# A change to a kernel

A Trainium2 kernel in raw Bass. Each change is traced through the code before it is run; then its result is given, and at the end why.

## The inputs

The reference program's inputs, by name, type and shape:

~~~text
x: float32 [64, 64, 1024]
itok_B_3_7: int32 [64]
itok_B_4_50: int32 [64]
L0_cond_A: float32 [8, 1024, 16]
L0_cond_B: float32 [8, 16, 1024]
L0_ffn_W_base: float32 [1024, 1024]
L0_ffn_b_base: float32 [1024]
L0_ffn_lora_A: float32 [16, 8, 1024]
L0_ffn_lora_B: float32 [16, 1024, 8]
L0_ffn_router_W: float32 [16, 1024]
L0_ffn_router_b: float32 [16]
L0_ffn_domain_prior: float32 [16]
L0_ffn_active: int32 [4]
L1_cond_A: float32 [64, 1024, 16]
L1_cond_B: float32 [64, 16, 1024]
L1_ffn_W: float32 [1024, 1024]
L1_ffn_b: float32 [1024]
L1_ffn_A: float32 [4, 8, 1024]
L1_ffn_Bm: float32 [4, 1024, 8]
L1_ffn_Wr: float32 [4, 1024]
~~~

## The kernel

This version passes the check below. Parts that the changes do not touch are left out, as marked.

~~~python
from contextlib import ExitStack
import concourse.bass as bass
from concourse import mybir
F32 = mybir.dt.float32
F32R = mybir.dt.float32r
BF16 = mybir.dt.bfloat16
I32 = mybir.dt.int32
ALU = mybir.AluOpType
ACT = mybir.ActivationFunctionType
AX = mybir.AxisListType
P = 128
D = 1024
KT = D // P
SEQS = 64
LEN = 64
RANK = 16
GROUP = 8
STEPS = SEQS // GROUP
TOK = GROUP * LEN
HALF = TOK // 2
HSEQ = GROUP // 2
HR_ = HSEQ * RANK
ADAPT0 = 8
EXP = 4
ER = 8
LR = EXP * ER
FC = EXP * (ER + 1)
HC = P + LR + 2
CH = 4
KC = KT // CH
TT = TOK // P
# ... lines 32 to 34 left out
WIDE = D + FC
WIDE_PARTS = ((slice(0, 384), 0), (slice(768, WIDE), 1), (slice(384, 768), 2))
F_PART = 1
F_AT = D - 768
QUARTERS = (2, 3, 0, 1)
EPS = 1e-12
L1ROWS = (slice(0, HR_), slice(HR_, P))
L0ROWS = (slice(HR_, P), slice(0, HR_))
E0ROWS = (slice(HR_, HR_ + LR), slice(0, LR))
E1ROWS = (slice(HR_ + LR, P), slice(LR, 2 * LR))
def two_layer_adapter_lora(nc, x_in, id0_row, all_ids, a0, b0_tab, ab1_tab, w0, w1, exp0, exp0_rows,
                           exp1_in, exp1_rows, bias, identity, marks, out):
    with ExitStack() as ctx:
        def sb(name, shape, dt=F32):
            return ctx.enter_context(nc.sbuf_tensor(name, shape, dt))
        def split(name, shape):
            return sb(name + "_hi", shape, F32R), sb(name + "_lo", shape, F32R)
        def sem(name):
# ... lines 53 to 75 stand in the diff
        sel = sb("sel", [P, 2, P], F32R)
        hsb = sb("hsb", [P, 2, P])
        hb = hsb[:, 1, LR:LR + 1]
        hts = tuple(t[:, 0:P] for t in c0s)
        hls = split("hls", [P, 2, P])
        f0s = sb("f0s", [P, 2, FC], F32R)
        f1s = sb("f1s", [P, 2, 2, FC], F32R)
        lp = sb("lp", [P, TT * P + HR_])
        lg = sb("lg", [P, TT, EXP])
        mx = sb("mx", [P, TT])
        ex = sb("ex", [P, TT, EXP])
        rs = sb("rs", [P, 2, TT])
        ident = sb("ident", [P, P])
        mark = sb("mark", [P, HALF + P], BF16)
        mask = mark[:, 0:HALF].rearrange("p (a t) -> p a t", a=1).to_broadcast([P, 2, HALF])
        adapter_of = mark[:, HALF:]
        idi = sb("idi", [P, 2, STEPS], I32)
        idf = sb("idf", [P, 2, STEPS])
        ids = sb("ids", [1, 2 * SEQS + EXP], I32)
        cb = sb("cb", [P, 2, EXP])
        bia = sb("bia", [P, 2, KT])
        bsum = sb("bsum", [P, KT])
# ... lines 98 to 115 stand in the diff
            sem(n) for n in ("ids_in", "ident_in", "marks_in", "exp0_in", "exp1_in", "rows_in", "a0_in"))
        w0_in = [sem(f"w0_in{i}") for i in range(KT)]
        w1_in = [sem(f"w1_in{i}") for i in range(KT)]
        x_in_sem = [sem(f"x_in{i}") for i in range(CH)]
        x0_in = [sem(f"x0_in{i}") for i in range(CH)]
# ... lines 121 to 132 stand in the diff
        b_hi, b_lo, a_hi, a_lo = (sem(n) for n in ("b_hi", "b_lo", "a_hi", "a_lo"))
        cm_done, c0_hi, c0_lo, sel_built, sel_done = (
            sem(n) for n in ("cm_done", "c0_hi", "c0_lo", "sel_built", "sel_done"))
        k1_hi, k1_lo, h_done, h_sum, h_copied, ht_done, ht_hi, ht_lo = (
            sem(n) for n in ("k1_hi", "k1_lo", "h_done", "h_sum", "h_copied", "ht_done", "ht_hi", "ht_lo"))
        m1_done, m1_hi, m1_lo, f1_lo = (sem(n) for n in ("m1_done", "m1_hi", "m1_lo", "f1_lo"))
        z_done, sm_step, exp_done, alpha_done, l_done, t_done, l_hi, l_lo = (
            sem(n) for n in ("z_done", "sm_step", "exp_done", "alpha_done", "l_done", "t_done", "l_hi", "l_lo"))
        z_sum, q_done, qm_done, c1_done, c1_hi, c1_lo = (
            sem(n) for n in ("z_sum", "q_done", "qm_done", "c1_done", "c1_hi", "c1_lo"))
        d_done, d_out = sem("d_done"), sem("d_out")
# ... lines 144 to 157 left out
        a_raw = abraw[:, :, 1, :].rearrange("p b (k r) -> p b k r", k=KT)
        def result_banks(last):
            return ps_d + [ps_p, ps_h] if last else ps_d
        def after_step(eng, signal, count):
            if not (isinstance(count, int) and count == 0):
                eng.wait_ge(signal, count)
        @block.sync
        def _(sp):
            def load_x(g, par, i):
                sp.dma_start(xraw[par][:, KC * i:KC * (i + 1), :],
                             x_in[bass.ds(g, 1), :, KC * i:KC * (i + 1), :]
                             .rearrange("a p k t -> p (a k) t")).then_inc(x_in_sem[i], 16)
            def values(first, count, limit):
                return nc.values_load_multi_w_load_instructions(
                    ids[0:1, bass.ds(first, count)], (mybir.EngineType.SP,), min_val=0, max_val=limit - 1)[1]
            def pick(g):
                return tuple(zip(values(g * GROUP, GROUP, ADAPT0), values(g * GROUP + SEQS, GROUP, SEQS)))
            def gather(picks, seqs):
                for b in seqs:
                    n0, n1 = picks[b]
                    sp.dma_start(b0raw[:, b, :],
                                 b0_tab[bass.ds(n0, 1)].rearrange("a p n -> p (a n)")).then_inc(gathered, 16)
                    sp.dma_start(abraw[:, b, :, :].rearrange("p a n -> p (a n)"),
# ... lines 181 to 212 stand in the diff
            def body(g, par, last):
                ahead = not (isinstance(g, int) and g >= STEPS - 2)
                if ahead:
                    picks = pick(g + 2)
                    sp.wait_ge(a_lo, g + 2)
                    gather(picks, range(GROUP))
                for i in range(CH):
                    sp.wait_ge(d_out, KT * g + KC * (i + 1))
                    sp.dma_start(out[bass.ds(g, 1), :, KC * i:KC * (i + 1), :]
                                 .rearrange("a p k t -> p (a k) t"),
                                 xraw[par][:, KC * i:KC * (i + 1), :]).then_inc(stored[i], 16)
                    if ahead and i > 0:
                        sp.wait_ge(stored[i - 1], 16 * g + 16)
                        load_x(g + 2, par, i - 1)
                if ahead:
                    sp.wait_ge(stored[CH - 1], 16 * g + 16)
                    load_x(g + 2, par, CH - 1)
            steps(sp, body, 3)
            for i in range(CH):
                sp.wait_ge(stored[i], 16 * STEPS)
        @block.tensor
        def _(pe):
            def product(acc, left, right, first=True, final=True):
                (lh, ll), (rh, rl) = left, right
                pe.matmul(acc, lh, rh, start=first, stop=False, skip_group_check=True)
                pe.matmul(acc, lh, rl, start=False, stop=False, skip_group_check=True)
                return pe.matmul(acc, ll, rh, start=False, stop=final, skip_group_check=True)
            def stacked(acc, high, low, right, first=True, final=True):
                n = right.shape[-1]
                pe.matmul(acc, high, right.rearrange("p a n -> p (a n)"), start=first, stop=False,
                          skip_group_check=True)
                return pe.matmul(acc[:, 0:n], low, right[:, 0, :], start=False, stop=final,
                                 skip_group_check=True)
            def part(pair, *index):
                return tuple(t[index] for t in pair)
            ALL = slice(None)
            def wide_product(n, adapters, weights, k):
                cols, at = WIDE_PARTS[n]
# ... lines 251 to 304 stand in the diff
                    high, low = (t[:, k, 1:3, :].rearrange("p a n -> p (a n)") for t in bst)
# ... lines 306 to 327 stand in the diff
                def route(layer, coefs, weights):
                    for j in range(TT):
                        if layer == 1 and j % 2 == 0:
                            pe.wait_ge(c1_lo, 2 * g + j // 2 + 1)
                        high, low = part(coefs, ALL, slice(j * P, (j + 1) * P))
                        mm = stacked(ps_z[:, j * 2 * FC:(j + 1) * 2 * FC], high, low,
                                     weights[:, j // 2, :, :] if layer else weights[:])
                    mm.then_inc(z_done, 1)
                def turn():
                    for j in range(TT):
                        at = j * P + (j // 2) * HR_
# ... lines 339 to 355 stand in the diff
                turn()
                wide(2, range(KT // 2, KT))
                product(ps_s[:], part(hts, ALL, ALL), part(k1, ALL, ALL), True, False)
                pe.wait_ge(l_lo, 4 * g + 2)
                for half in range(2):
                    cols = slice(half * HALF, (half + 1) * HALF)
                    mm = product(ps_s[:, cols], part(hls, ALL, half, ALL), part(k2, ALL, cols), False, True)
                mm.then_inc(q_done, 1)
                banks = result_banks(last)
                def from_layer0(m):
                    product(banks[m % len(banks)][:], part(m0s, ALL, slice(m * P, (m + 1) * P)), part(k1, ALL, ALL),
# ... lines 367 to 387 left out
                for m in range(KT):
                    if m >= len(banks):
                        pe.wait_ge(d_out, KT * g + (m + 1 - len(banks)))
                        from_layer0(m)
                    for half in range(2):
                        cols = slice(half * HALF, (half + 1) * HALF)
                        mm = product(banks[m % len(banks)][:, cols], part(m1x, ALL, half, slice(m * P, (m + 1) * P)),
                                     part(k2, ALL, cols), False, True)
                    mm.then_inc(d_done, 1)
            steps(pe, body)
        @block.scalar
        def _(act):
            def copy(dst, src):
                return act.activation(dst, src, ACT.Copy)
# ... lines 402 to 413 stand in the diff
                act.wait_ge(gathered, 16 * 2 * GROUP * (g + 1))
                for q in QUARTERS:
                    copy(b_quarter(bst[0], q), b_raw(q)).then_inc(b_hi, 1)
            def split_a(g):
                act.wait_ge(gathered, 16 * 2 * GROUP * (g + 1))
                copy(a1s[0][:].rearrange("p k (b r) -> p b k r", b=GROUP), a_raw).then_inc(a_hi, 1)
            def h_and_k1(g):
                act.wait_ge(h_sum, 2 * g + 2)
                copy(hsb[:, 1, HR_:HR_ + LR], hsb[:, 1, 0:LR]).then_inc(h_copied, 1)
                act.wait_ge(sel_done, g + 1)
                copy(k1[0][:], ps_s[:]).then_inc(k1_hi, 1)
# ... lines 425 to 482 stand in the diff
                if not first:
                    h_and_k1(g)
                if not last and not first:
                    split_b(g + 1)
                def wide_high(n):
                    cols, at = WIDE_PARTS[n]
                    width = min(cols.stop, D) - cols.start
                    act.wait_ge(m1_done, 3 * g + n + 1)
                    for half in range(2):
                        if n == F_PART:
                            copy(f1s[L1ROWS[half], half, 0, :], ps_d[at][L1ROWS[half], F_AT:F_AT + FC])
                        copy(m1x[0][L1ROWS[half], half, cols.start:cols.start + width],
                             ps_d[at][L1ROWS[half], 0:width]).then_inc(m1_hi, 1)
                def coef_high(layer):
                    act.wait_ge(t_done, 2 * g + layer + 1)
                    for half in range(2):
                        rows, cols = (E0ROWS, E1ROWS)[layer][half], slice(half * HALF, (half + 1) * HALF)
                        copy(k2[0][rows, cols], ps_t[rows, cols]).then_inc(l_hi, 1)
# ... lines 501 to 539 left out
        def _(dve):
            def low(dst, whole, high):
                return dve.tensor_tensor(dst, whole, high.bitcast(F32), ALU.subtract)
            def masked(g):
                dve.wait_ge(x_used, 2 * CH * (g + 1))
                dve.tensor_tensor(cm[:].rearrange("p (a t) -> p a t", a=2),
                                  ps_p[:].rearrange("p (a t) -> p a t", a=2), mask, ALU.mult).then_inc(cm_done, 1)
            def select(g):
                after_step(dve, sel_done, g)
                for half in range(2):
                    dve.tensor_scalar(sel[:, half, :], adapter_of, idf[:, half, bass.ds(g, 1)], None,
                                      ALU.is_equal).then_inc(sel_built, 1)
            def h_to_sbuf(g):
                whole = hsb[:].rearrange("p a n -> p (a n)")
                dve.wait_ge(h_done, g + 1)
                for half in range(2):
                    dve.tensor_reduce(whole[L1ROWS[half], 0:HC],
                                      ps_h[L1ROWS[1 - half], 0:2 * HC].rearrange("p (a n) -> p n a", a=2),
                                      AX.X, ALU.add).then_inc(h_sum, 1)
            def k1_low(g):
                dve.wait_ge(k1_hi, g + 1)
                low(k1[1][:], ps_s[:], k1[0][:]).then_inc(k1_lo, 1)
            def c0_low(g):
                dve.wait_ge(c0_hi, g + 1)
                low(c0s[1][:], cm[:], c0s[0][:]).then_inc(c0_lo, 1)
            def split_b(g):
                for n, q in enumerate(QUARTERS):
                    dve.wait_ge(b_hi, 4 * g + n + 1)
                    low(b_quarter(bst[1], q), b_raw(q), b_quarter(bst[0], q)).then_inc(b_lo, 1)
            def split_first_x(chunks):
                for i in chunks:
                    dve.wait_ge(x_hi, CH + i + 1)
                    low(xs[1][:, KC * i:KC * (i + 1), :], xraw[0][:, KC * i:KC * (i + 1), HALF:],
                        xs[0][:, KC * i:KC * (i + 1), :]).then_inc(x_first_lo, 1)
            def split_x_odd(g, par, chunks):
                for i in chunks:
                    dve.wait_ge(x_hi, 2 * CH * g + CH + i + 1)
                    low(xs[1][:, KC * i:KC * (i + 1), :], xraw[par][:, KC * i:KC * (i + 1), HALF:],
                        xs[0][:, KC * i:KC * (i + 1), :]).then_inc(x_lo_dve, 1)
            for t in (*hls, f1s, *k2):
# ... lines 580 to 654 stand in the diff
                if not first:
                    h_to_sbuf(g)
                    k1_low(g)
                if not last and not first:
                    split_b(g + 1)
                def wide_low(n):
                    cols, at = WIDE_PARTS[n]
                    width = min(cols.stop, D) - cols.start
                    to = slice(cols.start, cols.start + width)
                    for half in range(2):
                        dve.wait_ge(m1_hi, 6 * g + 2 * n + half + 1)
                        low(m1x[1][L1ROWS[half], half, to], ps_d[at][L1ROWS[half], 0:width],
                            m1x[0][L1ROWS[half], half, to]).then_inc(m1_lo, 1)
# ... lines 668 to 670 left out
                def coef_low(layer):
                    for half in range(2):
                        rows, cols = (E0ROWS, E1ROWS)[layer][half], slice(half * HALF, (half + 1) * HALF)
                        dve.wait_ge(l_hi, 4 * g + 2 * layer + half + 1)
                        low(k2[1][rows, cols], ps_t[rows, cols], k2[0][rows, cols]).then_inc(l_lo, 1)
                def softmax(layer):
                    at = 9 * g + (4 if layer else 0)
# ... lines 678 to 696 left out
                    dve.tensor_reduce(rs[:, 0, :], ex[:], AX.X, ALU.add).then_inc(sm_step, 1)
                    dve.wait_ge(sm_step, at + 4)
                    dve.reciprocal(rs[:, 1, :], rs[:, 0, :]).then_inc(sm_step, 1)
                    dve.wait_ge(sm_step, at + 5)
# ... lines 701 to 704 left out
                    dve.wait_ge(alpha_done, 2 * g + layer + 1)
                    to = lp[:, HR_:HR_ + TT * P].rearrange("p (j e r) -> p j e r", j=TT, r=ER)[
                        :, :, layer * EXP:(layer + 1) * EXP, :]
                    dve.tensor_tensor(to, zs[:, :, :, 0:ER],
                                      lg[:].rearrange("p j (e a) -> p j e a", a=1)
                                      .to_broadcast([P, TT, EXP, ER]), ALU.mult).then_inc(l_done, 1)
                wide_low(0)
                dve.wait_ge(ht_hi, 3 * g + 3)
                low(hts[1][:], ps_t[:, 0:P], hts[0][:])
                for half in range(2):
# ... lines 715 to 722 stand in the diff
                if first:
                    split_b(g + 1)
                dve.wait_ge(q_done, g + 1)
                for half in range(2):
                    cols = slice(half * HALF, (half + 1) * HALF)
                    dve.scalar_tensor_tensor(out=ps_s[:, cols], in0=ps_s[:, cols], scalar=hb,
                                             in1=mark[:, 0:HALF], op0=ALU.add, op1=ALU.mult
                                             ).then_inc(qm_done, 1)
                    dve.wait_ge(qm_done, 2 * g + half + 1)
                    dve.tensor_tensor(cm[:, cols], cm[:, cols], ps_s[:, cols], ALU.add).then_inc(c1_done, 1)
                for half in range(2):
                    cols = slice(half * HALF, (half + 1) * HALF)
# ... lines 735 to 747 left out
                banks = result_banks(last)
                for m in range(KT):
                    dve.wait_ge(d_done, KT * g + m + 1)
                    dve.scalar_tensor_tensor(out=xraw[par][:, m, :], in0=banks[m % len(banks)][:],
                                             scalar=bsum[:, m:m + 1], in1=xraw[par][:, m, :],
                                             op0=ALU.add, op1=ALU.add).then_inc(d_out, 1)
# ... lines 754 to 759 left out
        def _(pool):
            def low(dst, whole, high):
                return pool.tensor_tensor(dst, whole, high.bitcast(F32), ALU.subtract)
            def split_x(g, par, half, chunks):
                for i in chunks:
                    pool.wait_ge(x_hi, 2 * CH * g + CH * half + i + 1)
                    low(xs[1][:, KC * i:KC * (i + 1), :],
                        xraw[par][:, KC * i:KC * (i + 1), half * HALF:(half + 1) * HALF],
                        xs[0][:, KC * i:KC * (i + 1), :]).then_inc(x_lo, 1)
            def split_a(g):
                pool.wait_ge(a_hi, g + 1)
# ... lines 771 to 788 stand in the diff
                    split_x(g + 1, 1 - par, 1, (0, 2))
                    split_a(g + 1)
            steps(pool, body)
def kernel(x, itok_B_3_7, itok_B_4_50, L0_cond_A, L0_cond_B, L0_ffn_W_base, L0_ffn_b_base, L0_ffn_lora_A,
           L0_ffn_lora_B, L0_ffn_router_W, L0_ffn_router_b, L0_ffn_domain_prior, L0_ffn_active, L1_cond_A,
           L1_cond_B, L1_ffn_W, L1_ffn_b, L1_ffn_A, L1_ffn_Bm, L1_ffn_Wr):
    import numpy as np
    import concourse.bacc as bacc
    from concourse.bass_utils import run_bass_kernel_spmd
    x, id0, id1, A0, B0, W0, b0, EA, EB, RW, Rb, prior, active, A1, B1, W1, b1, LA, LB, WR = (
# ... lines 799 to 829 left out
        "exp1_in": tiles(np.concatenate([LA, WR[:, None, :]], axis=1)).transpose(2, 3, 0, 1).reshape(P, -1),
        "exp1_rows": LB.transpose(0, 2, 1).reshape(LR, D),
        "bias": tiles(np.stack([b0, b1])).transpose(1, 0, 2),
# ... lines 833 to 846 left out
~~~

## The check

Each version is built for the chip and then run in the instruction-level simulator with its race detector on. The run must end, and the outputs must be finite and agree with the reference within bounds. A version can fail by a data race, a semaphore race, a deadlock, NaN or inf, wrong values, a read of memory that it has not written, or a refusal by the build. The simulator fills memory that was never written with NaN and refuses most reads of bytes that still belong to an earlier tile. The race detector takes semaphore waits and drains, with what follows from them, as order. Queue order serves between TensorE's matmuls and transposes, except in the row-tile case below; on another engine it does not order a compute instruction's write after an earlier compute instruction's read, whatever the distance. It also counts as data races, when nothing orders them, two engines on one PSUM bank and 32-partition quadrant, reads included; two matmuls from different row tiles of one tiling mode into one bank and quadrant; and two Pool instructions in which different Q7 cores both read or both write the same 16 partitions, the cores being counted from each operand's start partition. A wait on an engine's compute instruction covers its earlier compute instructions. Most reads of SBUF or PSUM bytes last written under another tensor's name are refused, padding included.

## Change 1, to the kernel above

~~~diff
--- before.py
+++ after.py
@@ -53,23 +53,32 @@
             return ctx.enter_context(nc.semaphore(name))
         def bank(name):
             return ctx.enter_context(nc.psum_tensor(name, [P, 512], F32))
-        xraw = [sb(f"xraw{i}", [P, KT, TOK]) for i in range(2)]
-        slots = [t[:, KC * i:KC * (i + 1), :].rearrange("p k t -> p (k t)") for t in xraw for i in range(CH)]
+        xraw0 = sb("xraw0", [P, KT, TOK])
+        xraw1_at = nc.sbuf_base
+        xraw = [xraw0, sb("xraw1", [P, KT, TOK])]
+        x_second = tuple(nc.alloc_sbuf_tensor_at(f"x_second_{n}", [P, KT, HALF], F32R,
+                                                 offset=xraw1_at + i * KT * HALF * 4)
+                         for i, n in enumerate(("hi", "lo")))
         xs = split("xs", [P, KT, HALF])
         abraw = sb("abraw", [P, GROUP, 2, SLOT])
         b0raw = sb("b0raw", [P, GROUP, SLOT])
         bst = split("bst", [P, KT, 4, HR_])
+        a1s_at = nc.sbuf_base
         a1s = split("a1s", [P, KT, GROUP * RANK])
+        w1s_hi_at = nc.sbuf_base
         w1s_hi = sb("w1s_hi", [P, KT, WIDE], F32R)
         w1s_at = nc.sbuf_base
         w1s = (w1s_hi, sb("w1s_lo", [P, KT, WIDE], F32R))
+        a0_plain = nc.alloc_sbuf_tensor_at("a0_plain", [P, KT, ADAPT0 * RANK], F32, offset=a1s_at)
+        w0_plain = nc.alloc_sbuf_tensor_at("w0_plain", [P, KT, WIDE], F32, offset=w1s_hi_at)
         w1_plain = nc.alloc_sbuf_tensor_at("w1_plain", [P, KT, WIDE], F32, offset=w1s_at)
         m0s = split("m0s", [P, D])
         hr = sb("hr", [P, KT, 2, HC], F32R)
-        m1x = split("m1x", [P, 2, D])
-        k1_at = nc.sbuf_base
+        m1x_hi = sb("m1x_hi", [P, 2, D], F32R)
+        m1x_lo_at = nc.sbuf_base
+        m1x = (m1x_hi, sb("m1x_lo", [P, 2, D], F32R))
+        rows_plain = nc.alloc_sbuf_tensor_at("rows_plain", [P, D], F32, offset=m1x_lo_at)
         k1 = split("k1", [P, TOK])
-        k1_plain = nc.alloc_sbuf_tensor_at("k1_plain", [P, D], F32, offset=k1_at)
         k2 = split("k2", [P, TOK])
         c0s = split("c0s", [P, TOK])
         cm = sb("cm", [P, TOK])
@@ -98,18 +107,15 @@
         hr_hi, hr_lo = hr[:, :, 0, :], hr[:, :, 1, :]
         exp1_hi, exp1_lo = (w[:, :, D:WIDE] for w in w1s)
         zs = hsb[:].rearrange("p a n -> p (a n)")[:, 0:TT * FC].rearrange("p (j e c) -> p j e c", j=TT, e=EXP)
-        a0raw = b0raw[:].rearrange("p b n -> p (b n)")
-        w0raw = slots
-        m0f = rows_raw = k1_plain[:]
+        a0raw = a0_plain[:].rearrange("p k n -> p (k n)")
+        w0raw = [w0_plain[:, k, 0:D] for k in range(KT)]
+        rows_raw = rows_plain[:]
         w1raw = [w1_plain[:, k, 0:D] for k in range(KT)]
         exp0_raw = lp[:, 0:EXP * PACK].rearrange("p (e n) -> p e n", e=EXP)
         exp0_zl = exp0_raw[:, :, 0:KT * (ER + 1)].rearrange("p e (k c) -> p e k c", k=KT)
         exp0_cols = exp0_raw[:, :, KT * (ER + 1):PACK - 2].rearrange("p e (k r) -> p e k r", k=KT)
         exp0_routerb, exp0_prior = exp0_raw[:, :, PACK - 2], exp0_raw[:, :, PACK - 1]
-        exp0s = (exp1_hi, exp1_lo)
         exp1_raw = cm[:, 0:KT * FC].rearrange("p (k c) -> p k c", c=FC)
-        a0s = a1s
-        w0s = w1s
         ps_p, ps_s, ps_z, ps_h, ps_t = (bank(n) for n in ("ps_p", "ps_s", "ps_z", "ps_h", "ps_t"))
         ps_d = [bank(f"ps_d{i}") for i in range(3)]
         ids_in, ident_in, marks_in, exp0_in, exp1_sem, rows_in, a0_in = (
@@ -121,12 +127,10 @@
         gathered = sem("gathered")
         stored = [sem(f"stored{i}") for i in range(CH)]
         init_done = sem("init_done")
-        a0_hi, a0_lo, small_hi, small_lo, rows_hi, rows_lo = (
-            sem(n) for n in ("a0_hi", "a0_lo", "small_hi", "small_lo", "rows_hi", "rows_lo"))
-        w0_hi, w0_lo, w0_used, w1_hi, w1_lo = (
-            sem(n) for n in ("w0_hi", "w0_lo", "w0_used", "w1_hi", "w1_lo"))
-        m0_done, m0_hi, m0_copy, m0_lo, m0t_done, m0t_hi, m0t_lo = (
-            sem(n) for n in ("m0_done", "m0_hi", "m0_copy", "m0_lo", "m0t_done", "m0t_hi", "m0t_lo"))
+        small_hi, small_lo, rows_hi, rows_lo, w1_hi, w1_lo = (
+            sem(n) for n in ("small_hi", "small_lo", "rows_hi", "rows_lo", "w1_hi", "w1_lo"))
+        m0_done, m0_hi, m0_lo, m0t_done, m0t_copied = (
+            sem(n) for n in ("m0_done", "m0_hi", "m0_lo", "m0t_done", "m0t_copied"))
         x_first_lo = sem("x_first_lo")
         bias_step, ln_done = sem("bias_step"), sem("ln_done")
         x_hi, x_lo, x_lo_dve, x_used = (sem(n) for n in ("x_hi", "x_lo", "x_lo_dve", "x_used"))
@@ -181,32 +185,16 @@
                                  ab1_tab[bass.ds(n1, 1)].rearrange("a p n -> p (a n)")).then_inc(gathered, 16)
             sp.dma_start(ids[:], all_ids).then_inc(ids_in, 16)
             sp.dma_start(a0raw, a0).then_inc(a0_in, 16)
-            for k in range(4):
+            for k in range(KT):
                 sp.dma_start(w0raw[k], w0[k]).then_inc(w0_in[k], 16)
             sp.wait_ge(ids_in, 16)
-            experts = values(2 * SEQS, EXP, 16)
-            for e, n in enumerate(experts):
-                sp.dma_start(exp0_raw[:, e, :], exp0[bass.ds(n, 1)].rearrange("a p n -> p (a n)")
-                             ).then_inc(exp0_in, 16)
-            picks = pick(0)
-            sp.wait_ge(a0_lo, 1)
-            gather(picks, range(GROUP))
+            gather(pick(0), range(GROUP))
             for k in range(KT):
-                if k < KT - 1:
-                    sp.wait_ge(w0_used, k + 1)
-                else:
-                    sp.wait_ge(m0_done, 1)
                 sp.dma_start(w1raw[k], w1[k]).then_inc(w1_in[k], 16)
-            sp.wait_ge(m0t_done, 1)
-            for e, n in enumerate(experts):
-                r0 = E0ROWS[0].start + e * ER
-                sp.dma_start(rows_raw[r0:r0 + ER, :],
-                             exp0_rows[bass.ds(n, 1)].rearrange("a r o -> (a r) o")).then_inc(rows_in, 16)
-            sp.dma_start(rows_raw[E1ROWS[0], :], exp1_rows).then_inc(rows_in, 16)
+            picks = pick(1)
+            sp.wait_ge(x_used, 2 * CH)
             for i in range(CH):
-                sp.wait_ge(w0_lo, CH + i + 1)
                 load_x(1, 1, i)
-            picks = pick(1)
             sp.wait_ge(b_lo, 4)
             sp.wait_ge(a_lo, 1)
             gather(picks, range(GROUP))
@@ -251,54 +239,56 @@
                 return product(ps_d[at][:, 0:cols.stop - cols.start], part(adapters, ALL, k, ALL),
                                part(weights, ALL, k, cols), k == 0, k == KT - 1)
             def project(g, half):
+                first = isinstance(g, int) and g == 0
+                source = x_second if first and half == 1 else xs
                 pe.wait_ge(b_lo, 4 * g + 2 * half + 2)
                 if half == 0:
                     after_step(pe, cm_done, g)
                 for kc in range(CH):
-                    if isinstance(g, int) and g == 0:
-                        pe.wait_ge((x_lo, x_first_lo)[half], kc + 1)
+                    if first:
+                        pe.wait_ge(x_first_lo, 2 * kc + half + 1)
                     elif half == 0:
-                        pe.wait_ge(x_lo, 6 * g - 2 + kc + 1)
+                        pe.wait_ge(x_lo, 6 * g - 6 + kc + 1)
                     elif kc % 2 == 0:
-                        pe.wait_ge(x_lo, 6 * g - 2 + CH + kc // 2 + 1)
+                        pe.wait_ge(x_lo, 6 * g - 6 + CH + kc // 2 + 1)
                     else:
                         pe.wait_ge(x_lo_dve, 2 * g - 2 + kc // 2 + 1)
                     for k in range(KC * kc, KC * (kc + 1)):
                         cols = tuple(t[:, k, 2 - 2 * half:4 - 2 * half, :].rearrange("p a n -> p (a n)")
                                      for t in bst)
-                        mm = product(ps_p[:, half * HALF:(half + 1) * HALF], cols, part(xs, ALL, k, ALL),
+                        mm = product(ps_p[:, half * HALF:(half + 1) * HALF], cols, part(source, ALL, k, ALL),
                                      k == 0, k == KT - 1)
                     mm.then_inc(x_used, 1)
             def stay_busy(count):
                 for _ in range(count):
                     pe.matmul(ps_z[:], k2[0][:, 0:P], k2[1][:], start=True, stop=True, skip_group_check=True)
+            def plain(acc, left, right, k):
+                return pe.matmul(acc, left, right, start=k == 0, stop=k == KT - 1, skip_group_check=True)
             pe.wait_ge(init_done, 1)
-            stay_busy(18)
-            pe.wait_ge(a0_lo, 1)
+            stay_busy(9)
+            pe.wait_ge(a0_in, 16)
             for k in range(KT):
-                pe.wait_ge(w0_lo, k + 1)
-                for n in (0, 2):
-                    mm = wide_product(n, a0s, w0s, k)
-                if k == 4:
-                    pe.wait_ge(small_lo, 1)
-                for f in range(2 * (k - 4), 2 * (k - 3)) if k >= 4 else ():
-                    wide_product(F_PART, a0s, w0s, f).then_inc(*((w0_used, 1) if f < KT - 1 else (m0_done, 1)))
-            stay_busy(3)
+                pe.wait_ge(w0_in[k], 16)
+                for n in range(2):
+                    plain(ps_d[n][:], a0_plain[:, k, :], w0raw[k][:, n * TOK:(n + 1) * TOK], k)
+            pe.wait_ge(exp0_in, 16 * EXP)
+            for k in range(KT):
+                mm = plain(ps_d[2][:, 0:FC], a0_plain[:, k, :], exp0_zl[:, :, k, :], k)
+            mm.then_inc(m0_done, 1)
+            stay_busy(9)
+            def turn_m0():
+                for banks, m0 in (((ps_s, ps_t), m0s[0]), ((ps_z, ps_h), m0s[1])):
+                    for k in range(KT):
+                        mm = pe.transpose(banks[k // 4][:, (k % 4) * P:(k % 4 + 1) * P],
+                                          m0[:, k * P:(k + 1) * P].bitcast(F32), ident[:])
+                    mm.then_inc(m0t_done, 1)
+            project(0, 0)
             pe.wait_ge(ident_in, 16)
-            def turn_m0(k):
-                to = ps_s if k < KT // 2 else ps_t
-                return pe.transpose(to[:, (k % 4) * P:(k % 4 + 1) * P], m0f[:, k * P:(k + 1) * P], ident[:])
-            for n in range(3):
-                pe.wait_ge(m0_copy, n + 1)
-                for k in ((0, 1, 2), (6, 7), (3, 4, 5))[n]:
-                    mm = turn_m0(k)
-            mm.then_inc(m0t_done, 1)
-            stay_busy(14)
-            project(0, 0)
+            pe.wait_ge(m0_lo, 2)
+            turn_m0()
             project(0, 1)
-            pe.wait_ge(m0t_lo, 2)
-            pe.wait_ge(small_lo, 4)
-            pe.wait_ge(init_done, 1)
+            pe.wait_ge(m0t_copied, 4)
+            pe.wait_ge(small_lo, 3)
             def body(g, par, last):
                 after_step(pe, h_sum, 2 * g)
                 for k in range(KT):
@@ -306,22 +296,20 @@
                     mm = stacked(ps_h[:, 0:2 * HC], high, low, hr[:, k, :, :],
                                  k == 0, k == KT - 1)
                 mm.then_inc(h_done, 1)
-                pe.wait_ge(sel_built, 2 * g + 2)
-                pe.wait_ge(c0_lo, g + 1)
-                after_step(pe, c1_done, 2 * g)
-                for half in range(2):
-                    cols = slice(half * HALF, (half + 1) * HALF)
-                    pe.matmul(ps_s[:, cols], sel[:, half, :], c0s[0][:, cols], start=True, stop=False,
-                              skip_group_check=True)
-                    mm = pe.matmul(ps_s[:, cols], sel[:, half, :], c0s[1][:, cols], start=False, stop=True,
-                                   skip_group_check=True)
-                mm.then_inc(sel_done, 1)
+                first = isinstance(g, int) and g == 0
+                def selected():
+                    pe.wait_ge(sel_built, 2 * g + 2)
+                    pe.wait_ge(c0_lo, g + 1)
+                    after_step(pe, c1_done, 2 * g)
+                    for half in range(2):
+                        cols = slice(half * HALF, (half + 1) * HALF)
+                        pe.matmul(ps_s[:, cols], sel[:, half, :], c0s[0][:, cols], start=True, stop=False,
+                                  skip_group_check=True)
+                        mm = pe.matmul(ps_s[:, cols], sel[:, half, :], c0s[1][:, cols], start=False, stop=True,
+                                       skip_group_check=True)
+                    mm.then_inc(sel_done, 1)
                 def wide(n, chunks=range(KT)):
                     for k in chunks:
-                        if isinstance(g, int) and g == 0 and n == 0:
-                            if k > 1:
-                                stay_busy(3)
-                            pe.wait_ge(w1_lo, k + 1)
                         mm = wide_product(n, a1s, w1s, k)
                     if k == KT - 1:
                         mm.then_inc(m1_done, 1)
@@ -339,17 +327,29 @@
                         mm = pe.transpose(ps_t[:, j * P:(j + 1) * P], lp[:, at:at + P], ident[:])
                     mm.then_inc(t_done, 1)
                 pe.wait_ge(a_lo, g + 1)
-                after_step(pe, d_out, KT * g)
-                wide(0)
+                if first:
+                    pe.wait_ge(m0_lo, 3)
+                    for k in range(KT):
+                        pe.wait_ge(w1_lo, k + 1)
+                        for n in range(2):
+                            mm = wide_product(n, a1s, w1s, k)
+                            if k == KT - 1:
+                                mm.then_inc(m1_done, 1)
+                        if k == KT - 2:
+                            selected()
+                else:
+                    selected()
+                    after_step(pe, d_out, KT * g)
+                    wide(0)
                 pe.wait_ge(h_copied, g + 1)
                 after_step(pe, l_lo, 4 * g)
                 pe.transpose(ps_t[:, 0:P], hsb[:, 0, :], ident[:])
                 pe.transpose(ps_t[:, P:2 * P], hsb[:, 1, :], ident[:]).then_inc(ht_done, 1)
                 pe.wait_ge(k1_lo, g + 1)
-                pe.wait_ge(m0_lo, len(WIDE_PARTS))
                 after_step(pe, l_done, 2 * g)
                 route(0, k1, f0s)
-                wide(1)
+                if not first:
+                    wide(1)
                 wide(2, range(KT // 2))
                 pe.wait_ge(l_done, 2 * g + 1)
                 pe.wait_ge(ht_lo, g + 1)
@@ -402,12 +402,8 @@
             def split_x(g, par, half, chunks=range(CH)):
                 n = 2 * g + half
                 for i in chunks:
-                    if isinstance(g, int) and g == 0:
-                        act.wait_ge(x0_in[i], 16)
-                    else:
-                        act.wait_ge(x_in_sem[i], 16 * g)
-                    if not (isinstance(n, int) and n == 0):
-                        act.wait_ge(x_used, CH * n + (i + 1 - CH))
+                    act.wait_ge(x_in_sem[i], 16 * g)
+                    act.wait_ge(x_used, CH * n + (i + 1 - CH))
                     copy(xs[0][:, KC * i:KC * (i + 1), :],
                          xraw[par][:, KC * i:KC * (i + 1), half * HALF:(half + 1) * HALF]).then_inc(x_hi, 1)
             def split_b(g):
@@ -425,58 +421,42 @@
             def c0_high(g):
                 act.wait_ge(cm_done, g + 1)
                 copy(c0s[0][:], cm[:]).then_inc(c0_hi, 1)
-            act.wait_ge(a0_in, 16)
-            copy(a0s[0][:].rearrange("p k n -> p (k n)"), a0raw).then_inc(a0_hi, 1)
-            for k in range(KT):
-                if k == 4:
-                    act.wait_ge(exp0_in, 16 * EXP)
-                    copy(exp0s[0].rearrange("p k (e c) -> p e k c", e=EXP), exp0_zl).then_inc(small_hi, 1)
-                    copy(hr_hi[:, :, P:P + LR].rearrange("p k (e r) -> p e k r", e=EXP), exp0_cols
-                         ).then_inc(small_hi, 1)
-                act.wait_ge(w0_in[k], 16)
-                copy(w0s[0][:, k, 0:D], w0raw[k]).then_inc(w0_hi, 1)
+            act.wait_ge(exp0_in, 16 * EXP)
+            copy(hr_hi[:, :, P:P + LR].rearrange("p k (e r) -> p k e r", e=EXP), exp0_cols
+                 ).then_inc(small_hi, 1)
             act.wait_ge(bias_step, 1)
             act.activation(cb[:, 1, :], cb[:, 0, :], ACT.Ln).then_inc(ln_done, 1)
-            def m0_high(n):
-                cols, at = WIDE_PARTS[n]
-                width = min(cols.stop, D) - cols.start
-                to = slice(cols.start, cols.start + width)
-                if n == F_PART:
-                    copy(f0s[:, 0, :], ps_d[at][:, F_AT:F_AT + FC])
-                copy(m0s[0][:, to], ps_d[at][:, 0:width]).then_inc(m0_hi, 1)
-            split_x(0, 0, 0, range(CH))
+            act.wait_ge(ln_done, 1)
+            act.activation(ex[:, 0, :], cb[:, 1, :], ACT.Exp)
+            act.wait_ge(exp1_sem, 32)
+            copy(exp1_hi, exp1_raw).then_inc(small_hi, 1)
+            copy(hr_hi[:, :, P + LR:P + LR + 1], bia[:, 0, :].rearrange("p (k a) -> p k a", a=1)
+                 ).then_inc(small_hi, 1)
+            act.wait_ge(rows_in, 16 * (EXP + 1))
+            for half in (1, 0):
+                copy(m1x[0][L0ROWS[half], half, :], rows_raw[L0ROWS[0], :]).then_inc(rows_hi, 1)
+            for i in range(CH):
+                act.wait_ge(x0_in[i], 16)
+                for half, dst in enumerate((xs, x_second)):
+                    copy(dst[0][:, KC * i:KC * (i + 1), :],
+                         xraw[0][:, KC * i:KC * (i + 1), half * HALF:(half + 1) * HALF]).then_inc(x_hi, 1)
+            split_b(0)
             act.wait_ge(m0_done, 1)
-            for n in range(3):
-                act.wait_ge(m0_copy, n + 1)
-                m0_high(n)
-            act.wait_ge(m0t_done, 1)
-            for h, src in enumerate((ps_s, ps_t)):
-                copy(hr_hi[:, 4 * h:4 * h + 4, 0:P], src[:].rearrange("p (k n) -> p k n", n=P)
-                     ).then_inc(m0t_hi, 1)
-            split_b(0)
-            split_x(0, 0, 1, [0, 1])
+            for n in range(2):
+                copy(m0s[0][:, n * TOK:(n + 1) * TOK], ps_d[n][:]).then_inc(m0_hi, 1)
+            copy(f0s[:, 0, :], ps_d[2][:, 0:FC]).then_inc(m0_hi, 1)
+            split_a(0)
             for k in range(KT):
                 act.wait_ge(w1_in[k], 16)
                 copy(w1s[0][:, k, 0:D], w1raw[k]).then_inc(w1_hi, 1)
-                if k == 0:
-                    split_x(0, 0, 1, [2, 3])
                 if k == 1:
-                    act.wait_ge(exp1_sem, 32)
-                    copy(exp1_hi, exp1_raw).then_inc(small_hi, 1)
-                    copy(hr_hi[:, :, P + LR:P + LR + 1], bia[:, 0, :].rearrange("p (k a) -> p k a", a=1)
-                         ).then_inc(small_hi, 1)
-                if k == 2:
-                    split_a(0)
+                    for n, (dst, banks) in enumerate(((hr_hi, (ps_s, ps_t)), (hr_lo, (ps_z, ps_h)))):
+                        act.wait_ge(m0t_done, n + 1)
+                        for h in range(2):
+                            copy(dst[:, 4 * h:4 * h + 4, 0:P], banks[h][:].rearrange("p (k n) -> p k n", n=P)
+                                 ).then_inc(m0t_copied, 1)
                 if k == 4:
                     c0_high(0)
-            def experts_high():
-                act.wait_ge(rows_in, 16 * (EXP + 1))
-                for half in range(2):
-                    copy(m1x[0][L0ROWS[half], half, :], rows_raw[L0ROWS[0], :]).then_inc(rows_hi, 1)
-            act.wait_ge(ln_done, 1)
-            act.activation(ex[:, 0, :], cb[:, 1, :], ACT.Exp)
-            experts_high()
-            act.wait_ge(rows_lo, 2)
             h_and_k1(0)
             def body(g, par, last):
                 first = isinstance(g, int) and g == 0
@@ -580,75 +560,53 @@
                 dve.memset(t[:].bitcast(F32), 0.0)
             dve.memset(hr[:, :, :, HC - 1:HC].bitcast(F32), 0.0)
             dve.memset(hsb[:, 1, :], 0.0).then_inc(init_done, 1)
-            dve.wait_ge(a0_hi, 1)
-            low(a0s[1][:].rearrange("p k n -> p (k n)"), a0raw, a0s[0][:].rearrange("p k n -> p (k n)")
-                ).then_inc(a0_lo, 1)
-            for k in range(KT):
-                if k == 4:
-                    dve.wait_ge(small_hi, 2)
-                    dve.tensor_scalar(cb[:, 0, :], exp0_prior, EPS, None, ALU.add).then_inc(bias_step, 1)
-                    low(exp0s[1].rearrange("p k (e c) -> p e k c", e=EXP), exp0_zl,
-                        exp0s[0].rearrange("p k (e c) -> p e k c", e=EXP)).then_inc(small_lo, 1)
-                    low(hr_lo[:, :, P:P + LR].rearrange("p k (e r) -> p e k r", e=EXP), exp0_cols,
-                        hr_hi[:, :, P:P + LR].rearrange("p k (e r) -> p e k r", e=EXP)).then_inc(small_lo, 1)
-                dve.wait_ge(w0_hi, k + 1)
-                low(w0s[1][:, k, 0:D], w0raw[k], w0s[0][:, k, 0:D]).then_inc(w0_lo, 1)
-            dve.wait_ge(m0_done, 1)
-            for n in range(3):
-                cols, at = WIDE_PARTS[n]
-                width = min(cols.stop, D) - cols.start
-                dve.tensor_copy(m0f[:, cols.start:cols.start + width], ps_d[at][:, 0:width]).then_inc(m0_copy, 1)
-            for i, n in enumerate(range(3)):
-                cols, at = WIDE_PARTS[n]
-                width = min(cols.stop, D) - cols.start
-                to = slice(cols.start, cols.start + width)
-                dve.wait_ge(m0_hi, i + 1)
-                if n == F_PART:
-                    low(f0s[:, 1, :], ps_d[at][:, F_AT:F_AT + FC], f0s[:, 0, :])
-                low(m0s[1][:, to], ps_d[at][:, 0:width], m0s[0][:, to]).then_inc(m0_lo, 1)
-            for h, src in enumerate((ps_s, ps_t)):
-                dve.wait_ge(m0t_hi, h + 1)
-                low(hr_lo[:, 4 * h:4 * h + 4, 0:P], src[:].rearrange("p (k n) -> p k n", n=P),
-                    hr_hi[:, 4 * h:4 * h + 4, 0:P]).then_inc(m0t_lo, 1)
+            dve.wait_ge(small_hi, 1)
+            dve.tensor_scalar(cb[:, 0, :], exp0_prior, EPS, None, ALU.add).then_inc(bias_step, 1)
+            low(hr_lo[:, :, P:P + LR].rearrange("p k (e r) -> p k e r", e=EXP), exp0_cols,
+                hr_hi[:, :, P:P + LR].rearrange("p k (e r) -> p k e r", e=EXP)).then_inc(small_lo, 1)
+            dve.wait_ge(ln_done, 1)
+            dve.tensor_tensor(cb[:, 0, :], cb[:, 1, :], exp0_routerb, ALU.add).then_inc(bias_step, 1)
+            dve.wait_ge(small_hi, 3)
+            low(exp1_lo, exp1_raw, exp1_hi).then_inc(small_lo, 1)
+            low(hr_lo[:, :, P + LR:P + LR + 1], bia[:, 0, :].rearrange("p (k a) -> p k a", a=1),
+                hr_hi[:, :, P + LR:P + LR + 1]).then_inc(small_lo, 1)
+            dve.tensor_tensor(bsum[:], bia[:, 0, :], bia[:, 1, :], ALU.add).then_inc(bias_step, 1)
             dve.wait_ge(marks_in, 32)
             dve.tensor_copy(idf[:], idi[:]).then_inc(bias_step, 1)
+            for i, half in enumerate((1, 0)):
+                dve.wait_ge(rows_hi, i + 1)
+                low(m1x[1][L0ROWS[half], half, :], rows_raw[L0ROWS[0], :], m1x[0][L0ROWS[0], 0, :]
+                    ).then_inc(rows_lo, 1)
+            for i in range(CH):
+                for half, dst in enumerate((xs, x_second)):
+                    dve.wait_ge(x_hi, 2 * i + half + 1)
+                    low(dst[1][:, KC * i:KC * (i + 1), :],
+                        xraw[0][:, KC * i:KC * (i + 1), half * HALF:(half + 1) * HALF],
+                        dst[0][:, KC * i:KC * (i + 1), :]).then_inc(x_first_lo, 1)
             split_b(0)
-            split_first_x((0, 1))
+            for n in range(2):
+                cols = slice(n * TOK, (n + 1) * TOK)
+                dve.wait_ge(m0_hi, n + 1)
+                low(m0s[1][:, cols], ps_d[n][:], m0s[0][:, cols]).then_inc(m0_lo, 1)
+            dve.wait_ge(m0_hi, 3)
+            low(f0s[:, 1, :], ps_d[2][:, 0:FC], f0s[:, 0, :]).then_inc(m0_lo, 1)
+            dve.memset(lp[:], 0.0).then_inc(init_done, 1)
+            dve.wait_ge(a_hi, 1)
+            low(a1s[1][:].rearrange("p k (b r) -> p b k r", b=GROUP), a_raw,
+                a1s[0][:].rearrange("p k (b r) -> p b k r", b=GROUP)).then_inc(a_lo, 1)
             for k in range(KT):
                 dve.wait_ge(w1_hi, k + 1)
                 low(w1s[1][:, k, 0:D], w1raw[k], w1s[0][:, k, 0:D]).then_inc(w1_lo, 1)
-                if k == 0:
-                    split_first_x((2, 3))
-                if k == 1:
-                    dve.wait_ge(small_hi, 4)
-                    low(exp1_lo, exp1_raw, exp1_hi).then_inc(small_lo, 1)
-                    low(hr_lo[:, :, P + LR:P + LR + 1], bia[:, 0, :].rearrange("p (k a) -> p k a", a=1),
-                        hr_hi[:, :, P + LR:P + LR + 1]).then_inc(small_lo, 1)
-                if k == 2:
-                    dve.wait_ge(a_hi, 1)
-                    low(a1s[1][:].rearrange("p k (b r) -> p b k r", b=GROUP), a_raw,
-                        a1s[0][:].rearrange("p k (b r) -> p b k r", b=GROUP)).then_inc(a_lo, 1)
                 if k == 3:
-                    dve.wait_ge(bias_step, 2)
+                    dve.wait_ge(bias_step, 4)
                     dve.wait_ge(small_lo, 3)
                     masked(0)
                     select(0)
                 if k == 4:
                     h_to_sbuf(0)
+                if k == 5:
                     c0_low(0)
-            def routing_constants():
-                dve.tensor_tensor(bsum[:], bia[:, 0, :], bia[:, 1, :], ALU.add).then_inc(bias_step, 1)
-                dve.wait_ge(ln_done, 1)
-                dve.tensor_tensor(cb[:, 0, :], cb[:, 1, :], exp0_routerb, ALU.add).then_inc(bias_step, 1)
-                dve.wait_ge(bias_step, 4)
-                dve.memset(lp[:], 0.0).then_inc(init_done, 1)
-                dve.wait_ge(init_done, 2)
-            def experts_low():
-                dve.wait_ge(rows_hi, 2)
-                for half in range(2):
-                    low(m1x[1][L0ROWS[half], half, :], rows_raw[L0ROWS[0], :], m1x[0][L0ROWS[0], 0, :]
-                        ).then_inc(rows_lo, 1)
-            experts_low()
+            dve.wait_ge(init_done, 2)
             k1_low(0)
             def body(g, par, last):
                 first = isinstance(g, int) and g == 0
@@ -715,8 +673,6 @@
                     rows = E0ROWS[half]
                     ins = low(hls[1][rows, half, :], ps_t[rows, P:2 * P], hls[0][rows, half, :])
                 ins.then_inc(ht_lo, 1)
-                if first:
-                    routing_constants()
                 softmax(0)
                 wide_low(1)
                 coef_low(0)
@@ -771,18 +727,24 @@
                 low(a1s[1][:].rearrange("p k (b r) -> p b k r", b=GROUP), a_raw,
                     a1s[0][:].rearrange("p k (b r) -> p b k r", b=GROUP)).then_inc(a_lo, 1)
             pool.dma_start(ident[:], identity).then_inc(ident_in, 16)
-            pool.wait_ge(w0_in[0], 16)
-            for k in range(CH, KT):
-                pool.dma_start(w0raw[k], w0[k]).then_inc(w0_in[k], 16)
+            pool.wait_ge(ids_in, 16)
+            experts = nc.values_load_multi_w_load_instructions(
+                ids[0:1, bass.ds(2 * SEQS, EXP)], (mybir.EngineType.Pool,), min_val=0, max_val=15)[1]
+            for e, n in enumerate(experts):
+                pool.dma_start(exp0_raw[:, e, :], exp0[bass.ds(n, 1)].rearrange("a p n -> p (a n)")
+                               ).then_inc(exp0_in, 16)
+            pool.dma_start(exp1_raw.rearrange("p k c -> p (k c)"), exp1_in).then_inc(exp1_sem, 16)
+            pool.dma_start(bia[:], bias).then_inc(exp1_sem, 16)
             pool.dma_start(mark[:], marks).then_inc(marks_in, 16)
             pool.dma_start(idi[:], id0_row).then_inc(marks_in, 16)
+            for e, n in enumerate(experts):
+                r0 = E0ROWS[0].start + e * ER
+                pool.dma_start(rows_raw[r0:r0 + ER, :],
+                               exp0_rows[bass.ds(n, 1)].rearrange("a r o -> (a r) o")).then_inc(rows_in, 16)
+            pool.dma_start(rows_raw[E1ROWS[0], :], exp1_rows).then_inc(rows_in, 16)
             for i in range(CH):
-                pool.wait_ge(w0_lo, i + 2)
                 pool.dma_start(xraw[0][:, KC * i:KC * (i + 1), :], x_in[0, :, KC * i:KC * (i + 1), :]
                                ).then_inc(x0_in[i], 16)
-            pool.dma_start(exp1_raw.rearrange("p k c -> p (k c)"), exp1_in).then_inc(exp1_sem, 16)
-            pool.dma_start(bia[:], bias).then_inc(exp1_sem, 16)
-            split_x(0, 0, 0, range(CH))
             def body(g, par, last):
                 if not last:
                     split_x(g + 1, 1 - par, 0, range(CH))
~~~

### Trace

1. Hunks in order.
   - Names: xraw is split so that x_second (hi, lo) lies over xraw1. a0_plain lies over a1s_hi, w0_plain over w1s_hi, and rows_plain over the first row block of m1x_lo.
   - Views: a0raw, w0raw and rows_raw now point at these names; a0s, w0s and exp0s are gone.
   - Semaphores: a0_hi/lo, w0_hi/lo/used, m0_copy and m0t_hi/lo go; m0t_copied comes.
   - SP: the gather and w1 lose their waits; load_x(1) waits for x_used 8.
   - PE: plain fp32 products, transposes of m0s hi and lo into four banks, a new project(0), and selected() moved.
   - Act: a new prologue with reordered copies; rows_hi runs halves (1, 0).
   - DVE: the same, with the lp memset moved; routing_constants and experts_low go.
   - Pool: expert, row and x loads move here; split_x(0) goes.

2. Overlay sizes. HR_ = 64, FC = 36, WIDE = 1060, HC = 162. a0_plain is 8·128·4 = 4096 B, as is a1s_hi. Each x_second tensor is 8·256·4 = 8192 B, so the two fill xraw1's 16384 B. rows_plain takes 4096 B, half 0 of m1x_lo. The new names use bytes already allocated, so space does not grow.

3. Are the overlays overwritten too early? Act's split_a(0) and its w1 copies into w1s_hi stand after `act.wait_ge(m0_done, 1)`, and PE's last readers of a0_plain and w0_plain precede that increment. exp1_hi takes columns 1024..1060, which w0raw (0:D) does not touch. xraw1 is loaded after `sp.wait_ge(x_used, 2 * CH)`, when project(0, 1) has read x_second. That also covers the DVE's read of x_second hi, through x_first_lo. These close.

4. Can the new prologue hang? PE's project(0, 0) needs b_lo 2 and x_first_lo 1, 3, 5, 7; Act and DVE reach these without PE. turn_m0 needs m0_lo 2, which follows m0_done. Act at k == 1 needs m0t_done 1 and 2, and PE issues both before project(0, 1). DVE at k == 3 needs x_used 8, given by project(0, 1). DVE at k == 4 needs h_done 1, which needs m0t_copied 4 from Act at k == 1. Act's c0_high at k == 4 needs cm_done from DVE at k == 3, which needs only w1_hi 4. DVE's c0_low at k == 5 follows. PE's selected() after k == 6 needs c0_lo 1, issued before w1_lo 7. No cycle appears.

5. project counters: Pool's x_lo loses its four first increments, so "- 2" becomes "- 6". At g = 1, half 0, the waits are 1..4; half 1 waits for x_lo 5, 6 and x_lo_dve 1, 2. Pool adds 4 + 2 per step, so the constants agree.

6. Row experts on Act:
   `for half in (1, 0): copy(m1x[0][L0ROWS[half], half, :], rows_raw[L0ROWS[0], :]).then_inc(rows_hi, 1)`.
   L0ROWS[1] is 0:64 and L0ROWS[0] is 64:128. rows_hi = 1 therefore means that m1x_hi[0:64, 1] is written; rows_hi = 2 means that m1x_hi[64:128, 0] is written.

7. Does DVE read what each wait covers? For i = 0, half = 1 it waits rows_hi 1, then runs `low(m1x[1][L0ROWS[half], half, :], rows_raw[L0ROWS[0], :], m1x[0][L0ROWS[0], 0, :])`. The third operand is m1x_hi[64:128, 0], which Act writes in its second copy. Only rows_hi 2 would announce that write. The removed experts_low waited `rows_hi, 2` before either half.

8. Could another wait order it? DVE's earlier waits are small_hi 3 and marks_in 32; both come before Act's row copies. x_hi, which would follow both copies in Act's queue, is waited on only after this loop. Nothing orders Act's write against DVE's read. Act's second copy covers 1024 elements per partition, about a microsecond by the Trainium skill's ScalarE timing, so the two are likely to overlap in time as well.

9. The second trip: i = 1, half = 0 writes m1x_lo[64:128, 0], the very bytes of rows_raw[64:128]. The first trip read those bytes as in0 on the same DVE queue. Between them stands only rows_hi 2, which Act raises without waiting for the first low; rows_lo is not waited on there. Queue order on DVE does not count for a write after an earlier read. This is a second unordered pair. The in-place overlap inside trip two is element on element.

10. lp: `dve.memset(lp[:], 0.0)` now stands after m0_hi 3. The removed block waited bias_step 4 first; now that wait comes at k == 3, after the memset. Earlier DVE reads of lp are exp0_prior (ordered through bias_step 1, Act, m0_hi), exp0_cols in the hr_lo split (small_lo 1) and exp0_routerb (bias_step 2). Act's only wait on those is bias_step 1, and PE's m0_done does not depend on DVE's small_lo or bias_step 2. So the last two reads are unordered with the memset: a third pair. exp0_cols's read by Act and exp0_zl's by PE are closed by m0_hi 3.

11. Banks: turn_m0 fills ps_s, ps_t, ps_z and ps_h. Act reads each pair after m0t_done 1 or 2, and PE's h product writes ps_h after m0t_copied 4. The stay_busy writes to ps_z come before, in PE order. The ps_d reads by Act and DVE alternate through m0_hi; PE rewrites ps_d after m0_lo 3. This closes.

12. Weighing: the fault met first is the row split of step 7, where a wait of 1 guards data published by increment 2. It holds on every schedule as an unordered Act write and DVE read, joined by the two DVE pairs of steps 9 and 10. If the early read is applied before any write, the bytes are NaN fill, so an unwritten read or NaN is the alternative label. The expected report is a data race on m1x_hi, or on the rows_plain bytes.

Verdict before the run: it fails with a data race (chance of passing: 4 in 100).

### Result

The version failed with a data race.

~~~text
RaceCondition: Single-core race (core 0)
READ(m1x_hi) without proper synchronization with prior op WRITE(m1x_hi) which is Activation instruction #7, but this READ is only synchronized with Activation instructions through #6.
Prior Instruction I-2995 : ACT Activation out=[dt.float32r@m1x_hi_set+131072:[[2048, 64], [1, 1024]]] in=[dt.float32@rows_plain_54_set+65536:[[1024, 64], [1, 1024]], 0, 1, 0] func=ActivationFunctionType.Copy  update:S[rows_hi]++1
Current Instruction I-3396 : DVE TensorTensor wait:S[rows_hi]>=1 out=[dt.float32r@m1x_lo_set+1024:[[2048, 64], [1, 1024]]] in=[dt.float32@rows_plain_54_set+65536:[[1024, 64], [1, 1024]], dt.float32@m1x_hi_set+131072:[[2048, 64], [1, 1024]]] op=AluOpType.subtract  update:S[rows_lo]++1
~~~

## Trying a fix

Step 7: I-2995, Activation #7, is the second row copy, while I-3396 waits for rows_hi 1, reached at #6. Both lows need rows_hi 2. Step 9's overwrite needs rows_lo 1, which also covers step 10's lp reads. Separately, exp0_cols stayed (e, k, r) while its hr views became (k, e, r).

~~~diff
--- before.py
+++ after.py
@@ -423,5 +423,5 @@
                 copy(c0s[0][:], cm[:]).then_inc(c0_hi, 1)
             act.wait_ge(exp0_in, 16 * EXP)
-            copy(hr_hi[:, :, P:P + LR].rearrange("p k (e r) -> p k e r", e=EXP), exp0_cols
+            copy(hr_hi[:, :, P:P + LR].rearrange("p k (e r) -> p e k r", e=EXP), exp0_cols
                  ).then_inc(small_hi, 1)
             act.wait_ge(bias_step, 1)
@@ -563,6 +563,6 @@
             dve.wait_ge(small_hi, 1)
             dve.tensor_scalar(cb[:, 0, :], exp0_prior, EPS, None, ALU.add).then_inc(bias_step, 1)
-            low(hr_lo[:, :, P:P + LR].rearrange("p k (e r) -> p k e r", e=EXP), exp0_cols,
-                hr_hi[:, :, P:P + LR].rearrange("p k (e r) -> p k e r", e=EXP)).then_inc(small_lo, 1)
+            low(hr_lo[:, :, P:P + LR].rearrange("p k (e r) -> p e k r", e=EXP), exp0_cols,
+                hr_hi[:, :, P:P + LR].rearrange("p k (e r) -> p e k r", e=EXP)).then_inc(small_lo, 1)
             dve.wait_ge(ln_done, 1)
             dve.tensor_tensor(cb[:, 0, :], cb[:, 1, :], exp0_routerb, ALU.add).then_inc(bias_step, 1)
@@ -574,6 +574,7 @@
             dve.wait_ge(marks_in, 32)
             dve.tensor_copy(idf[:], idi[:]).then_inc(bias_step, 1)
+            dve.wait_ge(rows_hi, 2)
             for i, half in enumerate((1, 0)):
-                dve.wait_ge(rows_hi, i + 1)
+                after_step(dve, rows_lo, i)
                 low(m1x[1][L0ROWS[half], half, :], rows_raw[L0ROWS[0], :], m1x[0][L0ROWS[0], 0, :]
                     ).then_inc(rows_lo, 1)
~~~

Both row lows now follow Activation #7, and the second follows the first's read. The rows_lo wait covers the earlier DVE reads of lp before its memset. Restoring e, k, r order pairs 4 by 8 by 8 views on both sides; otherwise expert columns land wrongly. For rows_hi 2 Act needs only bias_step 1 from DVE, which DVE raises before its new wait, so no cycle is added. A hidden fault among the new overlays or values remains the main risk. Chance of passing: 80 in 100.

The patched version passed the check.

The pass confirms the cure: both row lows now follow Act's second row copy. The `rows_lo` wait and the `exp0_cols` order were not tested alone, so neither "Step 9's overwrite needs rows_lo 1" nor "expert columns land wrongly" is proven. The second low may no longer start before the first completes, which is the order that step 9 found missing. The patched version was not run on a chip.

## Why change 1 failed

The rule, from the overview page of the Trainium skill, the check and the printed message: engines synchronize only through semaphores, and a wait on an engine's compute instruction covers that instruction and the engine's earlier compute instructions, not a later one. Before the change, `experts_low` waited for `rows_hi` 2 before either half, which covered both copies in either order.

The second fault has its own rule: an elementwise instruction pairs its operands by position, so source and destination views need the same order of dimensions. `exp0_cols` is [P, 4, 8, 8], and the `p k e r` view of `hr_hi` was [P, 8, 4, 8]. The count of elements is equal, and the build did not refuse it; the likely result is wrong values.

A chip could be harmed by the race too: the engines run independently, so DVE can subtract stale `m1x_hi` and put a wrong low part in `m1x_lo` half 1 (not run).

The trace in hindsight. The verdict of a data race was right; step 7 decided it.

Step 4 is false where it says of `cm_done` "which needs only w1_hi 4". That block also waits for `x_used` 8, `small_lo` 3 and `bias_step` 4; no cycle follows.

Step 1 is wrong that the x loads move to Pool: the first step's `xraw[0]` loads were on Pool before and lose their `w0_lo` waits. Step 8's list of DVE's earlier waits leaves out `small_hi` 1 and `ln_done` 1, and `marks_in` is raised by Pool's DMAs, so it does not "come before Act's row copies" in Act's queue. None of these waits covers Act's second row copy, so its conclusion stands.

The pairs of steps 9 and 10 are ordered in the patched version by the one wait for `rows_lo` 1. No run shows that either pair fails the check by itself.

The trace missed the order of `exp0_cols`. The patched version restores it in Act's copy and in both destination-shaped views of DVE's low; that the old order gives wrong values was not run alone.

To carry over. When a producer loop's order changes, or one wait for the full count becomes a wait per trip, list which bytes each increment publishes and compare them with every operand of the trip it releases, fixed-index operands included. When a rearrange changes on one operand, compare the order of dimensions on the others as well.
